# A change to a kernel

A Trainium2 kernel in raw Bass. Each change is traced through the code before it is run; then its result is given, and at the end why.

## The inputs

From the reference program:

~~~python
kernel_name = 'mk_adaln_ffn_d2_seqx_r8_23f270'
~~~

The reference program's inputs, by name, type and shape:

~~~text
x: float32 [2, 512, 128]
cond_1024: float32 [2, 128]
mask_Bx1x1xS_ff0: float32 [2, 1, 1, 512]
L0_cond_c_attn_w: float32 [128, 384]
L0_cond_c_attn_b: float32 [384]
L0_cond_c_proj_w: float32 [128, 128]
L0_cond_c_proj_b: float32 [128]
L0_cond_uk_w: float32 [128, 128]
L0_cond_uk_b: float32 [128]
L0_cond_uv_w: float32 [128, 128]
L0_cond_uv_b: float32 [128]
L0_ffn_expert_tokens: float32 [8, 128]
L0_ffn_W1: float32 [8, 128, 512]
L0_ffn_b1: float32 [8, 512]
L0_ffn_W2: float32 [8, 512, 512]
L0_ffn_b2: float32 [8, 512]
L0_ffn_W3: float32 [8, 512, 128]
L0_ffn_b3: float32 [8, 128]
L1_cond_weight: float32 [1, 128, 128, 1]
L1_ffn_gate_w: float32 [128, 8]
L1_ffn_c_fc: float32 [8, 128, 512]
L1_ffn_fc_bias: float32 [8, 1, 512]
L1_ffn_c_proj: float32 [8, 512, 128]
L1_ffn_proj_bias: float32 [8, 1, 128]
~~~

## The kernel

This version passes the check below. Parts that the changes do not touch are left out, as marked.

~~~python
from contextlib import ExitStack
import concourse.bass as bass
from concourse import mybir
ALU = mybir.AluOpType
ACT = mybir.ActivationFunctionType
F32 = mybir.dt.float32
BF16 = mybir.dt.bfloat16
F16 = mybir.dt.float16
I32 = mybir.dt.int32
U32 = mybir.dt.uint32
AX_X = mybir.AxisListType.X
P = 128
B, S, D = 2, 512, 128
R = S // P
H, HD = 16, 8
G = 4
NG = H // G
KC = S // P
E = 8
HID = 512
HC = HID // P
# ... lines 22 to 31 left out
NB = (2 * B * S + E * (P - 1)) // P
# ... lines 33 to 37 left out
W_UP = 128.0
DOWN = 1.0 / (IN_UP * W_UP)
PRODUCTS = ((0, 0), (0, 1), (1, 0))
# ... lines 41 to 49 stand in the diff
    3 * E * HC + 6, 3 * E * HC + 6 + E)
N_ROWS = ROW_IMG + B
def score_units():
# ... lines 53 to 57 left out
UNITS = score_units()
# ... lines 59 to 62 left out
def build(nc, x, cond, mask, attn_w, attn_b, proj_w, proj_b, uk_w, uk_b, uv_w, uv_b,
          et, W1, b1, W2, b2, W3, b3, l1w, gate_w, c_fc, fc_b, c_proj, pr_b, out):
    ctx = ExitStack()
    with ctx:
# ... lines 67 to 72 left out
        x0_d = dram("x0_slots", (E * SLOTS0, 2 * D), F16)
        y0_d = dram("y0_slots", (NB * P, D), F32)
        x1_d = dram("x1_slots", (DUMP1 + P, D), F32)
# ... lines 76 to 83 stand in the diff
        a_sb = sb("a_sb", [P, B, R, D])
        a16_sb = sb("a16_sb", [P, B, R, 2, D], F16)
        ident = sb("ident", [P, P])
        identh = sb("identh", [P, P], F16)
        identb = sb("identb", [P, P], BF16)
        tri = sb("tri", [P, P], BF16)
# ... lines 90 to 99 left out
        bidx = sb("bidx", [1, NB, E])
# ... lines 101 to 128 left out
        with ExitStack() as at:
# ... lines 130 to 152 left out
            onT = sb("onT", [P, B, R, P], F32, at)
            aT = sb("aT", [P, B, R, P], F32, at)
            pimg = sb("pimg", [P, 2, S], F32, at)
            mrow = sb("mrow", [3 * G, 2, S], BF16, at)
            on_sb = sb("on_sb", [P, 2, H, HD], F32, at)
            mA = sb("mA", [P, B, KC, H], F32, at)
            qa = sb("qa", [MAX_ROW, 2, G, S], BF16, at)
            ka = sb("ka", [MAX_ROW, 2, G, IMG + S], BF16, at)
            rows_sb = sb("rows_sb", [P, D], F32, at)
            proj_sb = sb("proj_sb", [P, D], F32, at)
            nrm = sb("nrm", [P, B, 8], F32, at)
            causal_a = sb("causal_a", [P, P], BF16, at)
            causal_b = sb("causal_b", [P, P], BF16, at)
            hmask = sb("hmask", [P, H], F32, at)
            v_sb = sb("v_sb", [P, B, KC, H, HD + 1], F32, at)
            vimg = sb("vimg", [P, B], F32, at)
            kimg_bd = sb("kimg_bd", [P, B, H], F32, at)
            vimg_bd = sb("vimg_bd", [P, B, H, 32], F32, at)
            simg = sb("simg", [P, B, KC, H], F32, at)
            negm = sb("negm", [P, KC, G], F32, at)
            mr = sb("mr", [P, KC, G], F32, at)
            mp = sb("mp", [P, KC, 3, G], BF16, at)
            rden = sb("rden", [P, H], F32, at)
        w3_sb = [[sb(f"w3_sb{k}{q}", [P, E * P], F16) for q in range(2)] for k in range(HC)]
        b3_sb = sb("b3_sb", [P, E * D])
        fc_sb = sb("fc_sb", [P, E, HID])
        cp_sb = sb("cp_sb", [P, E, HC, D])
        prb_sb = sb("prb_sb", [P, E, D])
        back = sb("back", [P, B, R, 2, D])
        xcT = sb("xcT", [P, B, R, P])
        with ExitStack() as f0:
# ... lines 184 to 189 stand in the diff
        tg = sb("tg", [P, 2, CT, D])
        tgT = sb("tgT", [P, 2, CAP])
        hT = sb("hT", [P, 2, HC, CAP])
        z_sb = sb("z_sb", [P, 2, CT, D])
        def sems(names):
            return [sem(n) for n in names.split()]
        (x_in, rows_in, wqkv_in, uk_in, cond_in, mask_in, misc_in, b3_in, w_up, w_hi, w_lo, w3_lo, l1w_in,
         zero_out, const_out) = sems(
# ... lines 198 to 204 stand in the diff
            "xT_done xT_ready cols_done cols_ready img_done img_ready qkv_done qkv_ready hi_ready "
            "mid_ready parts_ready v_done v_ready simg_done simg_ready vimg_done vimg_ready "
            "var_ready sqrt_ready wc_ready wcT_done wcT_ready mask_ready kbd_ready vplace_ready")
        rows_out = [sem(f"rows_out{n}") for n in range(2 * B)]
        krest_out = [sem(f"krest_out{b}") for b in range(B)]
        a_done, a_used, m_parts, s_done, exp_done, pv_done, o_ready, cnt_ready, slot_ready, tab_ready, row0_ready = sems(
            "a_done a_used m_parts s_done exp_done pv_done o_ready cnt_ready slot_ready tab_ready row0_ready")
        qka_in = [sem(f"qka_in{n}") for n in range(2)]
        qkb_in = [sem(f"qkb_in{n}") for n in range(2)]
        sent0, tx_done, xgT_ready, mm1_done, gelu1_done, h1_ready, mm2_done, gelu2_done, h2_ready, \
# ... lines 215 to 221 stand in the diff
        x1_ready, xc_done, xc_ready, lg_done, lg_ready, cnt1_ready, rank1_done, slot1_ready, dl_ready, \
            th_ready, sent1 = sems(
                "x1_ready xc_done xc_ready lg_done lg_ready cnt1_ready rank1_done slot1_ready dl_ready "
                "th_ready sent1")
        tt_done, tgT_ready, fc_done, hT_ready, z_done, z_ready, r_ready, out_sent = sems(
# ... lines 227 to 232 left out
            def step(ins):
                nonlocal steps
                steps += 1
                ins.then_inc(stepped, 1)
                eng.wait_ge(stepped, steps)
# ... lines 238 to 246 left out
        def chunk_units(kc):
            return [k + 1 for k, u in enumerate(UNITS) if u[0] == kc]
        def b_pieces():
            out = [[] for _ in range(groups + 1)]
            for c in range(groups * KC + 1):
                n, kc = divmod(c, KC)
# ... lines 253 to 263 left out
        def merged(one, two):
            at = sorted([((i + 0.5) / len(one), 0, p) for i, p in enumerate(one)]
                        + [((i + 0.5) / len(two), 1, p) for i, p in enumerate(two)], key=lambda q: q[:2])
            return [p for _, _, p in at]
        by_group = b_pieces()
        schedule = []
        for n in range(groups + LAG):
            first = a_pieces(n) if n < groups + 1 else []
            if n == groups - 1:
                first = first + tail(0)
            schedule += merged(first, by_group[n - LAG] if n >= LAG else [])
        schedule += tail(1) + [("total",)]
        a_order = [p for p in schedule if p[0] not in ("s", "pv")]
        a_at = {p: i for i, p in enumerate(a_order)}
        pair = [ctx.enter_context(nc.psum_tensor(f"pair{n}", [P, 2, 512], F32)) for n in range(2)]
        single = [ctx.enter_context(nc.psum_tensor(f"bank{n}", [P, 512], F32)) for n in range(4, 8)]
        def bank(n):
            return pair[n // 2][:, n % 2, :] if n < 4 else single[n - 4][:, :]
# ... lines 282 to 285 left out
        def p_index(n, k):
            return n * NU + k - 1
        def chunk_of(w):
# ... lines 289 to 295 stand in the diff
            _, values = nc.values_load_multi_w_load_instructions(
                tab[0:1, row, bass.ds(first, n)], engines=[eng], min_val=0,
# ... lines 298 to 313 stand in the diff
        @block.sync
        def _(sp):
            sp.dma_start(x_sb[:, :, :, :], x.rearrange("b (p r) d -> p b r d", r=R)).then_inc(x_in, 16)
            for at_row, n, src in (
                    (ROW_B1, E * HC, b1.rearrange("e (c p) -> (e c) p", p=P)),
                    (ROW_B2, E * HC, b2.rearrange("e (c p) -> (e c) p", p=P)),
                    (ROW_FC, E * HC, fc_b.rearrange("e o (c p) -> (e o c) p", p=P)),
# ... lines 321 to 327 left out
            def store_parts(b):
                for i in range(2):
# ... lines 330 to 333 left out
                    for c, m in enumerate(which):
                        sp.dma_start(rows[c * HD:(c + 1) * HD].rearrange("d h t -> h d t"),
                                     part[:, n, m, 0:width]).then_inc(rows_out[n], 16)
            sp.wait_ge(consts, 1)
# ... lines 338 to 354 left out
            def load_a(n):
# ... lines 356 to 358 left out
                sp.dma_start(qa[:, n % 2], q_rows_d[b][:, g * G:(g + 1) * G, :]).then_inc(qka_in[n % 2], 16)
                sp.dma_start(ka[:, n % 2], k_rows_d[b][0:MAX_ROW, g * G:(g + 1) * G, :]
                             ).then_inc(qka_in[n % 2], 16)
# ... lines 362 to 385 left out
            def load_block(j, c, first):
                i, s, _ = block_of(j, c)
                if later(i, 2):
                    sp.wait_ge(tx_done, i - 1)
                sp.dma_start(xg[:, s].rearrange("p q d -> p (q d)"), x0_d[bass.ds(first, P), :]
                             ).then_inc(xg_in[s], 16)
            def store_block(j, c):
                i, s, _ = block_of(j, c)
                sp.wait_ge(y_ready, i + 1)
                sp.dma_start(y0_d[bass.ds(i * P, P), :], y_sb[:, s, :]).then_inc(y_out[s], 16)
# ... lines 396 to 398 left out
            first = table(mybir.EngineType.SP, 1, 0, LEAD + 4)
            for i in range(4):
                load_block(0, i, first[i])
# ... lines 402 to 410 stand in the diff
            for i in range(REST, NB):
                if i + 4 < NB:
                    load_block(0, i + 4, first[i - REST])
# ... lines 414 to 437 left out
                sp.wait_ge(r_ready, R * (b + 1))
                sp.dma_start(out[b].rearrange("(p r) d -> p r d", r=R), x_sb[:, b]).then_inc(out_sent, 16)
            sp.wait_ge(out_sent, 16 * B)
# ... lines 441 to 454 stand in the diff
                               base=0, pattern=[[-1, P]], channel_multiplier=1)
            pool.affine_select(out=causal_a[:, :], in_=causal_a[:, :], compare_op=ALU.is_ge, fill=MASKED,
                               base=0, pattern=[[-1, P]], channel_multiplier=1)
            pool.affine_select(out=causal_b[:, :], in_=causal_b[:, :], compare_op=ALU.is_ge, fill=MASKED,
                               base=0, pattern=[[1, P]], channel_multiplier=-1)
            pool.affine_select(out=tri[:, :], in_=tri[:, :], compare_op=ALU.is_ge, fill=0.0, base=-1,
                               pattern=[[1, P]], channel_multiplier=-1)
            pool.memset(mrowone[:, :, 1:IMG], 0.0)
            step(pool.affine_select(out=hmask[:, :], in_=hmask[:, :], compare_op=ALU.is_ge, fill=0.0,
                                    base=0, pattern=[[-HD, H]], channel_multiplier=1))
            step(pool.affine_select(out=hmask[:, :], in_=hmask[:, :], compare_op=ALU.is_ge, fill=0.0,
                                    base=HD - 1, pattern=[[HD, H]], channel_multiplier=-1))
            pool.tensor_copy(hsel[:, :, 0], hmask[:, :])
            pool.affine_select(out=place[:, :, 0:HD], in_=place[:, :, 0:HD], compare_op=ALU.not_equal,
                               fill=1.0, base=0, pattern=[[-HD, H], [-1, HD]], channel_multiplier=1)
            at_one = onec[:, :, HD].rearrange("p (g j) -> p g j", j=G)
            pool.affine_select(out=at_one, in_=at_one, compare_op=ALU.not_equal, fill=1.0, base=0,
                               pattern=[[0, NG], [-32, G]], channel_multiplier=1)
            any_f = {"allow_small_or_imprecise_dtypes": True}
            pool.iota(iota_e[:, :, :], [[0, R], [1, E]], base=0, channel_multiplier=0, **any_f)
            pool.iota(base0[:, :], [[SLOTS0, E]], base=0, channel_multiplier=0, **any_f)
            pool.iota(base1[:, :], [[CAP, E]], base=0, channel_multiplier=0, **any_f)
            pool.iota(tcut[:, :, :], [[0, E], [P, SLOTS0 // P]], base=0, channel_multiplier=0, **any_f)
# ... lines 478 to 483 stand in the diff
            x1_clear = x1_d[0:DUMP1].rearrange("(p w) d -> p (w d)", p=P)
            half = DUMP1 // P * D // 2
# ... lines 486 to 489 left out
            def load_weights(n):
                if n >= W_RING:
                    pool.wait_ge(w_lo, n - W_RING + 1)
                pool.dma_start(w_ring[n % W_RING][:, :, :], w_tile(n)[0].rearrange("e p n -> p e n")
                               ).then_inc(w_in[n % W_RING], 16)
# ... lines 495 to 502 stand in the diff
                load_weights(n)
            for n in range(W_EARLY):
# ... lines 505 to 507 left out
            def dispatch(b, rows, slots, dst, signal):
                for r in range(R):
                    for k in range(2):
                        pool.indirect_dma_start(
                            dst, bass.IndirectOffsetOnAxis(ap=slots[:, k, b, r:r + 1], axis=0),
# ... lines 513 to 525 left out
            def collect(slots, src, signals):
                for b in range(B):
                    for r in range(R):
                        for k in range(2):
                            pool.indirect_dma_start(
                                back[:, b, r, k, :], None, src,
                                bass.IndirectOffsetOnAxis(ap=slots[:, k, b, r:r + 1], axis=0)
                            ).then_inc(signals[b * R + r], 16)
            for s in range(2):
                pool.wait_ge(y_out[s], 16 * ((NB - s + 1) // 2))
# ... lines 536 to 544 left out
        def _(act):
# ... lines 546 to 558 left out
            for n in range(2 * B):
                b, i = divmod(n, 2)
                w = IMG + S if i else S
                src = k32[:, b, :] if i else q32[:, b, :]
                act.wait_ge(qkv_ready, n + 1)
                act.copy(part[:, n, 0, 0:w], src).then_inc(hi_ready, 1)
                act.wait_ge(mid_ready, n + 1)
# ... lines 566 to 575 stand in the diff
                if piece[0] != "s":
                    continue
                _, n, k = piece
# ... lines 579 to 590 left out
                kc, heads, _ = UNITS[k - 1]
                width = heads * (S - kc * P)
                act.activation(p_ring[:, w % P_RING, 0:width], bank(4 + v % 3)[:, 0:width], ACT.Exp
                               ).then_inc(exp_done, 1)
            act.wait_ge(pv_done, groups * KC)
# ... lines 596 to 603 stand in the diff
                                         bias=cols[:, bass.ds(e * HC + (bias_row + c), 1)], scale=DOWN)
                ins.then_inc(done, 1)
            def gelu1(j, c, e):
                i, s, _ = block_of(j, c)
                act.wait_ge(mm1_done, i + 1)
                if later(i, 1):
                    act.wait_ge(h1_ready, i)
# ... lines 611 to 636 stand in the diff
            for e in range(E):
                for c in range(HC):
                    act.wait_ge(fc_done, e * HC + c + 1)
                    if e >= 2 and c == 0:
                        act.wait_ge(z_done, e - 1)
                    act.activation(hT[:, e % 2, c, :], bank(2 + c % 2)[:, 0:CAP], ACT.Gelu,
                                   bias=cols[:, ROW_FC + e * HC + c:ROW_FC + e * HC + c + 1]
                                   ).then_inc(hT_ready, 1)
# ... lines 645 to 651 stand in the diff
                    ins = tr(bank(b)[:, r * P:(r + 1) * P], x_sb[:, b, r, :], ident[:, :])
                ins.then_inc(xT_done, 1)
            pe.wait_ge(rows_in, 16 * 9)
            pe.wait_ge(uk_in, 32)
            tr(bank(2)[:, 0:N_ROWS], rows_sb[0:N_ROWS, :], ident[0:N_ROWS, 0:N_ROWS])
            tr(bank(2)[:, P:2 * P], uk_sb, ident[:, :])
            tr(bank(2)[:, 2 * P:3 * P], uv_sb, ident[:, :]).then_inc(cols_done, 1)
            pe.wait_ge(xT_ready, 1)
            pe.wait_ge(wqkv_in, 16)
            mm(bank(4), wqkv[:, 0:D], xT[:, 0, :], start=True, stop=True).then_inc(qkv_done, 1)
            mm(bank(5), wqkv[:, D:2 * D], xT[:, 0, :], start=True, stop=True).then_inc(qkv_done, 1)
            pe.wait_ge(cols_ready, 1)
            mm(bank(3)[:, 0:B], ukT, cols[:, ROW_IMG:ROW_IMG + B], start=True, stop=True)
            mm(bank(3)[:, B:2 * B], uvT, cols[:, ROW_IMG:ROW_IMG + B], start=True, stop=True
               ).then_inc(img_done, 1)
            pe.wait_ge(xT_ready, 2)
            mm(bank(6), wqkv[:, 0:D], xT[:, 1, :], start=True, stop=True).then_inc(qkv_done, 1)
            mm(bank(7), wqkv[:, D:2 * D], xT[:, 1, :], start=True, stop=True).then_inc(qkv_done, 1)
            for b in range(B):
                for kc in range(KC):
# ... lines 672 to 677 stand in the diff
                    ins = mm(bank(3)[:, g * P:(g + 1) * P],
                             hsel[:, g * G:(g + 1) * G, :].rearrange("p h c -> p (h c)"),
                             vplace[:, g * G:(g + 1) * G, :].rearrange("p h c -> p (h c)"),
# ... lines 681 to 683 left out
            for b in range(B):
                pe.wait_ge(qkv_ready, 2 * b + 1)
                for t in range(KC):
                    at_c = (b * KC + t) * H
                    ins = mm(bank(2)[:, at_c:at_c + H], q32[:, b, t * P:(t + 1) * P], kimg_bd[:, b, :],
# ... lines 689 to 692 left out
            for b in range(B):
                ins = tr(bank(3)[:, b * P:(b + 1) * P], wc_sb[:, b, :], ident[:, :])
# ... lines 695 to 699 left out
            def score(n, t, hp):
                b, g = divmod(n, NG)
                pe.wait_ge(qka_in[n % 2], 32 * (n // 2 + 1))
                n_keys = (t + 1) * P
                for i in range(2):
                    j = 2 * hp + i
                    to = a_bank(("score", n, t, hp))[:, i, :]
                    mm(to[:, 0:n_keys], qa[:, n % 2, j, t * P:(t + 1) * P],
# ... lines 708 to 730 left out
            def values(n, kc):
# ... lines 732 to 739 left out
                for k in chunk_units(kc):
                    _, heads, j0 = UNITS[k - 1]
# ... lines 742 to 748 left out
            for piece in schedule:
# ... lines 750 to 786 left out
                elif kind == "route":
                    b, = arg
                    pe.wait_ge(a_used, a_at[("aT", b)] + 1)
                    for r in range(R):
                        ins = mm(to[:, r * E:(r + 1) * E], aT[:, b, r, :], cols[:, ROW_ET:ROW_ET + E],
                                 start=True, stop=True)
                elif kind == "count":
                    b, = arg
                    pe.wait_ge(cnt_ready, b + 1)
                    ins = mm(to[:, 0:E], tri[:, :], cntb[:, 0, b, :], start=True, stop=(b == 0))
                    for b_ in range(b):
                        ins = mm(to[:, 0:E], onesb[:, :], cntb[:, 0, b_, :], start=False, stop=(b_ == b - 1))
                else:
                    for b in range(B):
                        ins = mm(to[:, 0:E], onesb[:, :], cntb[:, 0, b, :], start=(b == 0), stop=(b == B - 1))
                ins.then_inc(a_done, 1)
            def transpose_x(j, c):
                i, s, turn = block_of(j, c)
                pe.wait_ge(xg_in[s], 16 * (turn + 1))
                if later(i, 1):
                    pe.wait_ge(xgT_ready, i)
                to = bank(0).bitcast(F16)
                for q in range(2):
                    ins = tr(to[:, q * P:(q + 1) * P], xg[:, s, q, :], identh[:, :])
                ins.then_inc(tx_done, 1)
            def first_layer(j, c, e):
                i, s, _ = block_of(j, c)
                pe.wait_ge(xgT_ready, i + 1)
                if later(i, 2):
                    pe.wait_ge(gelu1_done, i - 1)
                for m in range(HC):
                    for n, (wq, xq) in enumerate(PRODUCTS):
                        ins = mm(bank(1 + s)[:, m * P:(m + 1) * P], w1_sb[m][wq][:, bass.ds(e * P, P)],
                                 xgT[:, s, xq, :], start=(n == 0), stop=(n == len(PRODUCTS) - 1))
                ins.then_inc(mm1_done, 1)
# ... lines 822 to 836 stand in the diff
                if later(i, 1):
                    pe.wait_ge(y_ready, i)
                for k in range(HC):
                    for n, (wq, hq) in enumerate(PRODUCTS):
                        ins = mm(bank(5)[:, 0:D], h2[:, s, hq, k * P:(k + 1) * P],
                                 w3_sb[k][wq][:, bass.ds(e * P, P)], start=(k == 0 and n == 0),
                                 stop=(k == HC - 1 and n == len(PRODUCTS) - 1))
                ins.then_inc(mm3_done, 1)
# ... lines 845 to 876 stand in the diff
                b, r = divmod(q, R)
                pe.wait_ge(x1_ready, q + 1)
                if q >= 2:
                    pe.wait_ge(xc_ready, q - 1)
                mm(bank(q % 2)[:, 0:D], wcT_sb[:, b, :], x_sb[:, b, r, :], start=True, stop=True)
                mm(bank(q % 2)[:, D:2 * D], x_sb[:, b, r, :], wcT_sb[:, b, :], start=True, stop=True
                   ).then_inc(xc_done, 1)
                if q:
                    pe.wait_ge(xc_ready, q)
                    ins = mm(bank(2)[:, (q - 1) * E:q * E], xcT[:, (q - 1) // R, (q - 1) % R, :],
                             gate_sb[:, :], start=True, stop=True)
            pe.wait_ge(xc_ready, B * R)
            mm(bank(2)[:, (B * R - 1) * E:B * R * E], xcT[:, B - 1, R - 1, :], gate_sb[:, :], start=True,
# ... lines 890 to 892 left out
            for n in range(2 * B):
                to = bank(3)[:, n * E:(n + 1) * E]
                ins = mm(to, tri[:, :], c1[:, n, :], start=True, stop=(n == 0))
                for before in range(n):
                    ins = mm(to, onesb[:, :], c1[:, before, :], start=False, stop=(before == n - 1))
            ins.then_inc(rank1_done, 1)
            def transpose_t(e):
# ... lines 900 to 902 left out
                for c in range(CT):
                    k = P if c < CT - 1 else LAST
                    ins = tr(bank(e % 2)[:, c * P:c * P + k], tg[0:k, e % 2, c, :], ident[0:k, 0:k])
# ... lines 906 to 914 left out
            def project(e):
                pe.wait_ge(hT_ready, (e + 1) * HC)
# ... lines 917 to 935 left out
        def _(dve):
            step = stepper(dve, dve_step)
            tt, ts, copy = dve.tensor_tensor, dve.tensor_scalar, dve.tensor_copy
            dve.memset(zeros, 0.0).then_inc(zeroed, 1)
# ... lines 940 to 952 left out
            tt(mpart[:, 2, :], mres[:, :], mpart[:, 1, :], ALU.subtract).then_inc(mask_ready, 1)
# ... lines 954 to 958 left out
            copy(cols[:, :], bank(2)[:, 0:N_ROWS])
            copy(ukT, bank(2)[:, P:2 * P])
            copy(uvT, bank(2)[:, 2 * P:3 * P]).then_inc(cols_ready, 1)
            dve.wait_ge(cols_ready, 1)
            def qkv(n):
                b, i = divmod(n, 2)
                dve.wait_ge(qkv_done, n + 1)
                if i == 0:
                    ts(q32[:, b, :], bank(4 + n), cols[:, ROW_QKV:ROW_QKV + 1], SM_SCALE, ALU.add, ALU.mult
# ... lines 968 to 971 left out
            def residue(n):
                b, i = divmod(n, 2)
# ... lines 974 to 976 left out
                tt(res[:, i, 0:w], src, part[:, n, 0, 0:w], ALU.subtract).then_inc(mid_ready, 1)
            def last_part(n):
                b, i = divmod(n, 2)
                w = IMG + S if i else S
                dve.wait_ge(act_step, n + 1)
                tt(part[:, n, 2, 0:w], res[:, i, 0:w], part[:, n, 1, 0:w], ALU.subtract
# ... lines 983 to 985 left out
            dve.memset(k32[:, :, 0:IMG], 0.0)
            step(ts(vimg[:, :], bank(3)[:, B:2 * B], cols[:, ROW_UV:ROW_UV + 1], None, ALU.add))
            step(ts(k32[:, :, 0], bank(3)[:, 0:B], cols[:, ROW_UK:ROW_UK + 1], None, ALU.add))
            qkv(1)
            residue(0)
            for b in range(B):
                ins = ts(kimg_bd[:, b, :], hmask[:, :], k32[:, b, 0:1], None, ALU.mult)
            ins.then_inc(kbd_ready, 1)
            dve.wait_ge(consts, 1)
            last_part(0)
            residue(1)
            ts(vplace, place, vimg[:, 0:1], None, ALU.mult).then_inc(vplace_ready, 1)
            qkv(2)
            last_part(1)
# ... lines 1000 to 1008 left out
            ts(vplace, place, vimg[:, 1:2], None, ALU.mult).then_inc(vplace_ready, 1)
# ... lines 1010 to 1012 left out
            step(tt(nrm[:, :, 4], nrm[:, :, 3], nrm[:, :, 3], ALU.mult))
            step(tt(nrm[:, :, 5], nrm[:, :, 4], nrm[:, :, 1], ALU.mult))
            step(ts(nrm[:, :, 6], nrm[:, :, 5], -0.5, 1.5, ALU.mult, ALU.add))
            step(tt(nrm[:, :, 7], nrm[:, :, 6], nrm[:, :, 3], ALU.mult))
            last_part(2)
            residue(3)
            for b in range(B):
                ins = ts(wc_sb[:, b, :], wc_sb[:, b, :], nrm[:, b, 7:8], None, ALU.mult)
# ... lines 1021 to 1026 left out
            copy(simg[:, :, :, :].rearrange("p b t h -> p (b t h)"), bank(2)[:, 0:B * KC * H]
                 ).then_inc(simg_ready, 1)
            dve.wait_ge(wcT_done, 1)
            copy(wcT_sb[:, :, :].rearrange("p b i -> p (b i)"), bank(3)[:, 0:B * P]).then_inc(wcT_ready, 1)
            dve.wait_ge(simg_ready, 1)
            def maxima(n):
# ... lines 1033 to 1042 left out
                tt(mp[:, :, 2, :], mr[:, :, :], mp[:, :, 1, :], ALU.subtract).then_inc(m_parts, 1)
# ... lines 1044 to 1055 left out
            for piece in schedule:
# ... lines 1057 to 1059 left out
                if kind == "pv":
                    n, kc = arg
                    if kc == KC - 1:
# ... lines 1063 to 1065 left out
                        copy(o_sb[:, n % O_RING, :], bank(7)).then_inc(o_ready, 1)
# ... lines 1067 to 1077 left out
                elif kind == "maxT":
# ... lines 1079 to 1081 left out
                    copy(mrow[:, n % 2, :], flat.bitcast(BF16)[0:3 * G, 0:S]).then_inc(a_used, 1)
# ... lines 1083 to 1090 left out
                elif kind == "onT":
                    b, r = arg
                    copy(onT[:, b, r, :], flat[:, 0:P]).then_inc(a_used, 1)
# ... lines 1094 to 1107 left out
                elif kind == "route":
                    b, = arg
                    copy(lg[:, b].rearrange("p r e -> p (r e)"), flat[:, 0:R * E]).then_inc(a_used, 1)
# ... lines 1111 to 1115 left out
                    copy(cntb[:, 0, b, :], cnt[:, 0, b, :]).then_inc(cnt_ready, 1)
                elif kind == "count":
# ... lines 1118 to 1126 left out
                    copy(slot0[:, :, b, :], slot_f[:, :, b, :]).then_inc(slot_ready, 1)
                else:
# ... lines 1129 to 1138 left out
                    step(tt(endblk[:, :, :], ended[:, :, :],
                            nblk[0:1, :].rearrange("p (o e) -> p o e", o=1).broadcast_to(wide), ALU.mult))
                    dve.tensor_reduce(tabf[:, 0, :], ended[:, :, :], AX_X, ALU.add)
                    step(dve.tensor_reduce(tabf[:, 1, :], endblk[:, :, :], AX_X, ALU.add))
                    step(tt(tabf[:, 2, :], bidx[:, :, 0], tabf[:, 1, :], ALU.subtract))
                    step(ts(tabf[:, 3, :], tabf[:, 2, :], float(P), None, ALU.mult))
                    step(dve.scalar_tensor_tensor(out=tabf[:, 4, :], in0=tabf[:, 0, :], scalar=float(SLOTS0),
                                                  in1=tabf[:, 3, :], op0=ALU.mult, op1=ALU.add))
# ... lines 1147 to 1149 left out
                    step(tt(shift[:, :], cumb[:, :], nblk[:, :], ALU.subtract))
                    step(dve.scalar_tensor_tensor(out=shift[:, :], in0=shift[:, :], scalar=float(P),
                                                  in1=base0[:, :], op0=ALU.mult, op1=ALU.subtract))
                    for k in range(2):
                        for b in range(B):
                            ins = tt(pick[:, k, b], oh[:, k, b],
                                     shift[:, :].rearrange("p (o e) -> p o e", o=1).broadcast_to([P, R, E]),
                                     ALU.mult)
# ... lines 1158 to 1164 left out
            def copy_x(j, c):
                i, s, _ = block_of(j, c)
                dve.wait_ge(tx_done, i + 1)
                if later(i, 2):
# ... lines 1169 to 1174 stand in the diff
                if later(i, 2):
                    dve.wait_ge(mm2_done, i - 1)
                ts(h1[:, s, 0, :], h32[:, 0], IN_UP, None, ALU.mult).then_inc(hi1_ready, 1)
                dve.wait_ge(hi1_ready, i + 1)
                dve.scalar_tensor_tensor(out=h1[:, s, 1, :], in0=h32[:, 0], scalar=IN_UP, in1=h1[:, s, 0, :],
                                         op0=ALU.mult, op1=ALU.subtract).then_inc(h1_ready, 1)
            def split_2(j, c):
                i, s, _ = block_of(j, c)
                dve.wait_ge(gelu2_done, i + 1)
                if later(i, 2):
                    dve.wait_ge(mm3_done, i - 1)
                ts(h2[:, s, 0, :], h32[:, 1], IN_UP, None, ALU.mult).then_inc(hi2_ready, 1)
                dve.wait_ge(hi2_ready, i + 1)
                dve.scalar_tensor_tensor(out=h2[:, s, 1, :], in0=h32[:, 1], scalar=IN_UP, in1=h2[:, s, 0, :],
                                         op0=ALU.mult, op1=ALU.subtract).then_inc(h2_ready, 1)
            def result(j, c, e):
                i, s, turn = block_of(j, c)
                dve.wait_ge(mm3_done, i + 1)
                if later(i, 2):
                    dve.wait_ge(y_out[s], 16 * turn)
                dve.scalar_tensor_tensor(out=y_sb[:, s, :], in0=bank(5)[:, 0:D], scalar=DOWN,
                                         in1=b3_sb[:, bass.ds(e * D, D)], op0=ALU.mult, op1=ALU.add
                                         ).then_inc(y_ready, 1)
# ... lines 1198 to 1205 stand in the diff
            of = table(mybir.EngineType.DVE, 0, 0, LEAD)
# ... lines 1207 to 1231 stand in the diff
            for q in range(B * R):
                b, r = divmod(q, R)
                dve.wait_ge(back_in[q], 32)
                step(tt(back[:, b, r, 0, :], back[:, b, r, 0, :], back[:, b, r, 1, :], ALU.add))
                dve.scalar_tensor_tensor(out=x_sb[:, b, r, :], in0=back[:, b, r, 0, :], scalar=0.5,
                                         in1=x_sb[:, b, r, :], op0=ALU.mult, op1=ALU.add
                                         ).then_inc(x1_ready, 1)
                if q:
                    give_xc = divmod(q - 1, R)
                    dve.wait_ge(xc_done, q)
                    copy(a_sb[:, give_xc[0], give_xc[1], :], bank((q - 1) % 2)[:, 0:D])
                    copy(xcT[:, give_xc[0], give_xc[1], :], bank((q - 1) % 2)[:, D:2 * D]
                         ).then_inc(xc_ready, 1)
            dve.wait_ge(xc_done, B * R)
            copy(a_sb[:, B - 1, R - 1, :], bank((B * R - 1) % 2)[:, 0:D])
            copy(xcT[:, B - 1, R - 1, :], bank((B * R - 1) % 2)[:, D:2 * D]).then_inc(xc_ready, 1)
            dve.wait_ge(lg_done, 1)
            step(copy(lg[:, :, :, :].rearrange("p b r e -> p (b r e)"), bank(2)[:, 0:B * R * E]))
# ... lines 1250 to 1253 left out
            copy(cntb[:, :, :, :], cnt[:, :, :, :]).then_inc(cnt1_ready, 1)
            tt(dl[:, :, :], top_v[:, :, :, 0], top_v[:, :, :, 1], ALU.subtract).then_inc(dl_ready, 1)
# ... lines 1256 to 1258 left out
            step(copy(by_kb[:, :, 0, :], bank(3)[:, 0:2 * B * E].rearrange("p (q e) -> p q e", e=E)))
# ... lines 1260 to 1278 left out
            def copy_t(e):
                dve.wait_ge(tt_done, e + 1)
                if e >= 2:
                    dve.wait_ge(fc_done, (e - 1) * HC)
                copy(tgT[:, e % 2, :], bank(e % 2)[:, 0:CAP]).then_inc(tgT_ready, 1)
# ... lines 1284 to 1299 left out
            for q in range(B * R):
# ... lines 1301 to 1305 left out
                dve.scalar_tensor_tensor(out=x_sb[:, b, r, :], in0=back[:, b, r, 1, :],
                                         scalar=p_sb[:, 1, b, r:r + 1], in1=x_sb[:, b, r, :],
                                         op0=ALU.mult, op1=ALU.add).then_inc(r_ready, 1)
# ... lines 1309 to 1331 left out
~~~

## The check

Each version is built for the chip and then run in the instruction-level simulator with its race detector on. The run must end, and the outputs must be finite and agree with the reference within bounds. A version can fail by a data race, a semaphore race, a deadlock, NaN or inf, wrong values, a read of memory that it has not written, or a refusal by the build. The simulator fills memory that was never written with NaN and refuses most reads of bytes that still belong to an earlier tile.

## Change 1, to the kernel above

~~~diff
--- before.py
+++ after.py
@@ -41,9 +41,9 @@
 W_TILES = HC * HC + 2 * HC
 W_EARLY = HC * HC + HC
 W_RING = 4
-LEAD = 3
-PAIRS = (NB - LEAD - 4) // 2
-REST = LEAD + 2 * PAIRS
+LEAD, UNROLL = 3, 4
+LOOPS = (NB - LEAD - 4) // UNROLL
+REST = LEAD + LOOPS * UNROLL
 DUMP1 = E * CAP
 ROW_B1, ROW_B2, ROW_FC, ROW_QKV, ROW_PROJ, ROW_UK, ROW_UV, ROW_ET, ROW_IMG = (
     0, E * HC, 2 * E * HC, 3 * E * HC, 3 * E * HC + 3, 3 * E * HC + 4, 3 * E * HC + 5,
@@ -76,8 +76,7 @@
         y1_d = dram("y1_slots", (DUMP1 + P, D), F32)
         def sb(name, shape, dt=F32, stack=ctx):
             return stack.enter_context(nc.sbuf_tensor(name, shape, dt))
-        w2_sb = [[[sb(f"w2_sb{k}{m}{q}", [P, E * P], F16) for q in range(2)] for m in range(HC)]
-                 for k in range(HC)]
+        w2_sb = [[sb(f"w2_sb{k}{q}", [P, E * HID], F16) for q in range(2)] for k in range(HC)]
         w1_sb = [[sb(f"w1_sb{m}{q}", [P, E * P], F16) for q in range(2)] for m in range(HC)]
         w_ring = [sb(f"w_ring{n}", [P, E, P]) for n in range(W_RING)]
         x_sb = sb("x_sb", [P, B, R, D])
@@ -184,6 +183,7 @@
             xg = sb("xg", [P, 2, 2, D], F16, f0)
             xgT = sb("xgT", [P, 2, 2, P], F16, f0)
             h32 = sb("h32", [P, 2, HID], F32, f0)
+            z32 = sb("z32", [P, HID], F32, f0)
             h1 = sb("h1", [P, 2, 2, HID], F16, f0)
             h2 = sb("h2", [P, 2, 2, HID], F16, f0)
             y_sb = sb("y_sb", [P, 2, D], F32, f0)
@@ -198,7 +198,8 @@
             "x_in rows_in wqkv_in uk_in cond_in mask_in misc_in b3_in w_up w_hi w_lo w3_lo l1w_in "
             "zero_out const_out")
         w_in = [sem(f"w_in{n}") for n in range(W_RING)]
-        pool_step, dve_step, act_step, consts, zeroed = sems("pool_step dve_step act_step consts zeroed")
+        pool_step, dve_step, act_step, ident_ready, consts, zeroed = sems(
+            "pool_step dve_step act_step ident_ready consts zeroed")
         (xT_done, xT_ready, cols_done, cols_ready, img_done, img_ready, qkv_done, qkv_ready, hi_ready,
          mid_ready, parts_ready, v_done, v_ready, simg_done, simg_ready, vimg_done, vimg_ready,
          var_ready, sqrt_ready, wc_ready, wcT_done, wcT_ready, mask_ready, kbd_ready, vplace_ready) = sems(
@@ -215,7 +216,7 @@
             mm3_done, y_ready = sems(
                 "sent0 tx_done xgT_ready mm1_done gelu1_done h1_ready mm2_done gelu2_done h2_ready "
                 "mm3_done y_ready")
-        hi1_ready, hi2_ready = sems("hi1_ready hi2_ready")
+        hi1_ready, hi2_ready, z_copied, tz_done = sems("hi1_ready hi2_ready z_copied tz_done")
         xg_in = [sem(f"xg_in{n}") for n in range(2)]
         y_out = [sem(f"y_out{n}") for n in range(2)]
         back_in = [sem(f"back_in{n}") for n in range(B * R)]
@@ -289,7 +290,7 @@
             n, k = divmod(w, NU)
             return n * KC + UNITS[k][0]
         def block_of(j, c):
-            return 2 * j + c, c % 2, j + c // 2
+            return UNROLL * j + c, c % 2, UNROLL // 2 * j + c // 2
         def later(count, least):
             return not isinstance(count, int) or count >= least
         def table(eng, row, first, n):
@@ -298,16 +299,16 @@
                 max_val=(E - 1) if row == 0 else E * SLOTS0 - P,
                 skip_runtime_bounds_check_because="the table's values are clamped when it is made")
             return values
-        w2_tiles = [(k, m) for k in range(HC) for m in range(HC)]
         def w_tile(n):
             cols_of = lambda c: slice(c * P, (c + 1) * P)
+            by_expert = lambda t, at: t[:, :].rearrange("p (e n) -> p e n", e=E)[:, :, at]
             if n < HC * HC:
-                k, m = w2_tiles[n]
-                return W2[:, cols_of(k), cols_of(m)], w2_sb[k][m]
+                k, m = divmod(n, HC)
+                return W2[:, cols_of(k), cols_of(m)], [by_expert(t, cols_of(m)) for t in w2_sb[k]]
+            k = (n - HC * HC) % HC
             if n < HC * HC + HC:
-                return W1[:, :, cols_of(n - HC * HC)], w1_sb[n - HC * HC]
-            k = n - HC * HC - HC
-            return W3[:, cols_of(k), :], w3_sb[k]
+                return W1[:, :, cols_of(k)], [by_expert(t, cols_of(0)) for t in w1_sb[k]]
+            return W3[:, cols_of(k), :], [by_expert(t, cols_of(0)) for t in w3_sb[k]]
         width = ZERO_COLS // D
         n_clear = E * SLOTS0 // P // width + 4
         block = ctx.enter_context(nc.Block())
@@ -402,9 +403,9 @@
             for i in range(LEAD):
                 load_block(0, i + 4, first[i + 4])
                 store_block(0, i)
-            with sp.Fori(0, PAIRS) as j:
-                first = table(mybir.EngineType.SP, 1, 2 * j + (LEAD + 4), 2)
-                for n in range(2):
+            with sp.Fori(0, LOOPS) as j:
+                first = table(mybir.EngineType.SP, 1, UNROLL * j + (LEAD + 4), UNROLL)
+                for n in range(UNROLL):
                     load_block(j, LEAD + n + 4, first[n])
                     store_block(j, LEAD + n)
             first = table(mybir.EngineType.SP, 1, REST + 4, NB - REST - 4) if REST + 4 < NB else ()
@@ -441,14 +442,15 @@
         @block.gpsimd
         def _(pool):
             step = stepper(pool, pool_step)
-            for t, v in ((ident, 0.0), (identb, 0.0), (identh, 0.0), (causal_a, 0.0), (causal_b, 0.0), (tri, 1.0),
+            step(pool.memset(ident[:, :], 0.0))
+            pool.affine_select(out=ident[:, :], in_=ident[:, :], compare_op=ALU.not_equal, fill=1.0, base=0,
+                               pattern=[[-1, P]], channel_multiplier=1).then_inc(ident_ready, 1)
+            for t, v in ((identb, 0.0), (identh, 0.0), (causal_a, 0.0), (causal_b, 0.0), (tri, 1.0),
                          (onesb, 1.0), (hmask, 1.0)):
                 last = pool.memset(t[:, :], v)
             pool.memset(mrowzero[:, :, :], 0.0)
             pool.memset(mrowone[:, :, :], 1.0)
             step(pool.memset(early[:, 0:3], 0.0))
-            pool.affine_select(out=ident[:, :], in_=ident[:, :], compare_op=ALU.not_equal, fill=1.0, base=0,
-                               pattern=[[-1, P]], channel_multiplier=1)
             pool.affine_select(out=identb[:, :], in_=identb[:, :], compare_op=ALU.not_equal, fill=1.0,
                                base=0, pattern=[[-1, P]], channel_multiplier=1)
             pool.affine_select(out=identh[:, :], in_=identh[:, :], compare_op=ALU.not_equal, fill=1.0,
@@ -478,6 +480,7 @@
             pool.iota(bidx[:, :, :], [[1, NB], [0, E]], base=0, channel_multiplier=0, **any_f)
             pool.iota(dump[:, :], [[0, 1]], base=DUMP1, channel_multiplier=1, **any_f).then_inc(consts, 1)
             pool.wait_ge(zeroed, 1)
+            pool.wait_ge(qka_in[1], 32)
             x0_clear = x0_d.rearrange("(n p w) d -> n p (w d)", p=P, w=width)
             for n in range(E * SLOTS0 // P // width):
                 pool.dma_start(x0_clear[n], zeros.bitcast(F16)).then_inc(zero_out, 16)
@@ -495,8 +498,8 @@
             def low_part(n):
                 pool.wait_ge(w_hi, n + 1)
                 _, (hi, lo) = w_tile(n)
-                pool.tensor_tensor(lo[:, :], w_ring[n % W_RING][:, :, :].rearrange("p e n -> p (e n)"),
-                                   hi[:, :], ALU.subtract).then_inc(w_lo, 1)
+                pool.tensor_tensor(lo, w_ring[n % W_RING][:, :, :],
+                                   hi, ALU.subtract).then_inc(w_lo, 1)
                 if n + W_RING < W_TILES:
                     load_weights(n + W_RING)
             for n in range(W_RING):
@@ -566,10 +569,10 @@
                 act.copy(part[:, n, 1, 0:w], res[:, i, 0:w]).then_inc(act_step, 1)
             def high_part(n):
                 act.wait_ge(w_in[n % W_RING], 16 * (n // W_RING + 1))
-                tile = w_ring[n % W_RING][:, :, :].rearrange("p e n -> p (e n)")
+                tile = w_ring[n % W_RING][:, :, :]
                 act.activation(tile, tile, ACT.Copy, scale=W_UP).then_inc(w_up, 1)
                 act.wait_ge(w_up, n + 1)
-                act.copy(w_tile(n)[1][0][:, :], tile).then_inc(w_hi, 1)
+                act.copy(w_tile(n)[1][0], tile).then_inc(w_hi, 1)
             act.wait_ge(zero_out, 16 * n_clear)
             act.wait_ge(parts_ready, 2 * B)
             for piece in schedule:
@@ -596,8 +599,8 @@
             act.wait_ge(a_done, a_at[("on", B - 1, R - 1)] + 1)
             for n in range(W_EARLY, W_TILES):
                 act.wait_ge(w_in[n % W_RING], 16 * (n // W_RING + 1))
-                tile = w_ring[n % W_RING][:, :, :].rearrange("p e n -> p (e n)")
-                act.activation(w_tile(n)[1][0][:, :], tile, ACT.Copy, scale=W_UP).then_inc(w_hi, 1)
+                tile = w_ring[n % W_RING][:, :, :]
+                act.activation(w_tile(n)[1][0], tile, ACT.Copy, scale=W_UP).then_inc(w_hi, 1)
             def hidden_units(i, e, got, to, bias_row, done):
                 for c in range(HC):
                     ins = act.activation(to[:, c * P:(c + 1) * P], got[:, c * P:(c + 1) * P], ACT.Gelu,
@@ -611,26 +614,27 @@
                 hidden_units(i, e, bank(1 + s), h32[:, 0], ROW_B1, gelu1_done)
             def gelu2(j, c, e):
                 i, s, _ = block_of(j, c)
-                act.wait_ge(mm2_done, i + 1)
+                act.wait_ge(tz_done, i + 1)
                 if later(i, 1):
                     act.wait_ge(h2_ready, i)
-                hidden_units(i, e, bank(3 + s), h32[:, 1], ROW_B2, gelu2_done)
+                hidden_units(i, e, bank(4), h32[:, 1], ROW_B2, gelu2_done)
             act.wait_ge(tab_ready, 1)
             act.wait_ge(a_used, len(a_order))
-            of = table(mybir.EngineType.Activation, 0, 0, LEAD + 1)
+            of = table(mybir.EngineType.Activation, 0, 0, LEAD + 2)
             gelu1(0, 0, of[0])
+            gelu1(0, 1, of[1])
             for i in range(LEAD):
-                gelu1(0, i + 1, of[i + 1])
+                gelu1(0, i + 2, of[i + 2])
                 gelu2(0, i, of[i])
-            with act.Fori(0, PAIRS) as j:
-                of = table(mybir.EngineType.Activation, 0, 2 * j + LEAD, 3)
-                for n in range(2):
-                    gelu1(j, LEAD + n + 1, of[n + 1])
+            with act.Fori(0, LOOPS) as j:
+                of = table(mybir.EngineType.Activation, 0, UNROLL * j + LEAD, UNROLL + 2)
+                for n in range(UNROLL):
+                    gelu1(j, LEAD + n + 2, of[n + 2])
                     gelu2(j, LEAD + n, of[n])
             of = table(mybir.EngineType.Activation, 0, REST, NB - REST)
             for i in range(REST, NB):
-                if i + 1 < NB:
-                    gelu1(0, i + 1, of[i + 1 - REST])
+                if i + 2 < NB:
+                    gelu1(0, i + 2, of[i + 2 - REST])
                 gelu2(0, i, of[i - REST])
             act.wait_ge(dl_ready, 1)
             act.activation(th[:, :, :], dl[:, :, :], ACT.Tanh, scale=0.5).then_inc(th_ready, 1)
@@ -645,7 +649,7 @@
         @block.tensor
         def _(pe):
             mm, tr = pe.matmul, pe.transpose
-            pe.wait_ge(consts, 1)
+            pe.wait_ge(ident_ready, 1)
             pe.wait_ge(x_in, 16)
             for b in range(B):
                 for r in range(R):
@@ -672,6 +676,7 @@
                     ins = mm(bank(b)[:, kc * P:(kc + 1) * P], xT[:, b, kc * P:(kc + 1) * P],
                              wqkv[:, 2 * D:3 * D], start=True, stop=True)
                 ins.then_inc(v_done, 1)
+            pe.wait_ge(consts, 1)
             for b in range(B):
                 pe.wait_ge(vplace_ready, b + 1)
                 for g in range(NG):
@@ -822,15 +827,21 @@
             def second_layer(j, c, e):
                 i, s, _ = block_of(j, c)
                 pe.wait_ge(h1_ready, i + 1)
-                if later(i, 2):
-                    pe.wait_ge(gelu2_done, i - 1)
+                if later(i, 1):
+                    pe.wait_ge(z_copied, i)
+                for k in range(HC):
+                    for n, (wq, hq) in enumerate(PRODUCTS):
+                        ins = mm(bank(3), h1[:, s, hq, k * P:(k + 1) * P], w2_sb[k][wq][:, bass.ds(e * HID, HID)],
+                                 start=(k == 0 and n == 0), stop=(k == HC - 1 and n == len(PRODUCTS) - 1))
+                ins.then_inc(mm2_done, 1)
+            def transpose_z(j, c):
+                i, _, _ = block_of(j, c)
+                pe.wait_ge(z_copied, i + 1)
+                if later(i, 1):
+                    pe.wait_ge(gelu2_done, i)
                 for m in range(HC):
-                    for k in range(HC):
-                        for n, (wq, hq) in enumerate(PRODUCTS):
-                            ins = mm(bank(3 + s)[:, m * P:(m + 1) * P], w2_sb[k][m][wq][:, bass.ds(e * P, P)],
-                                     h1[:, s, hq, k * P:(k + 1) * P], start=(k == 0 and n == 0),
-                                     stop=(k == HC - 1 and n == len(PRODUCTS) - 1))
-                ins.then_inc(mm2_done, 1)
+                    ins = tr(bank(4)[:, m * P:(m + 1) * P], z32[:, m * P:(m + 1) * P], ident[:, :])
+                ins.then_inc(tz_done, 1)
             def third_layer(j, c, e):
                 i, s, _ = block_of(j, c)
                 pe.wait_ge(h2_ready, i + 1)
@@ -845,32 +856,37 @@
             pe.wait_ge(tab_ready, 1)
             pe.wait_ge(a_used, len(a_order))
             pe.wait_ge(w_lo, W_EARLY)
-            of = table(mybir.EngineType.PE, 0, 0, LEAD + 1)
+            of = table(mybir.EngineType.PE, 0, 0, LEAD + 2)
             transpose_x(0, 0)
             transpose_x(0, 1)
             first_layer(0, 0, of[0])
+            transpose_x(0, 2)
+            first_layer(0, 1, of[1])
             for i in range(LEAD):
-                transpose_x(0, i + 2)
-                first_layer(0, i + 1, of[i + 1])
                 second_layer(0, i, of[i])
+                first_layer(0, i + 2, of[i + 2])
+                transpose_x(0, i + 3)
+                transpose_z(0, i)
                 if i == 0:
                     pe.wait_ge(w3_lo, HC)
                 if i:
                     third_layer(0, i - 1, of[i - 1])
-            with pe.Fori(0, PAIRS) as j:
-                of = table(mybir.EngineType.PE, 0, 2 * j + (LEAD - 1), 4)
-                for n in range(2):
-                    transpose_x(j, LEAD + n + 2)
-                    first_layer(j, LEAD + n + 1, of[n + 2])
+            with pe.Fori(0, LOOPS) as j:
+                of = table(mybir.EngineType.PE, 0, UNROLL * j + (LEAD - 1), UNROLL + 3)
+                for n in range(UNROLL):
                     second_layer(j, LEAD + n, of[n + 1])
+                    first_layer(j, LEAD + n + 2, of[n + 3])
+                    transpose_x(j, LEAD + n + 3)
+                    transpose_z(j, LEAD + n)
                     third_layer(j, LEAD + n - 1, of[n])
             of = table(mybir.EngineType.PE, 0, REST - 1, NB - REST + 1)
             for i in range(REST, NB):
+                second_layer(0, i, of[i + 1 - REST])
                 if i + 2 < NB:
-                    transpose_x(0, i + 2)
-                if i + 1 < NB:
-                    first_layer(0, i + 1, of[i + 2 - REST])
-                second_layer(0, i, of[i + 1 - REST])
+                    first_layer(0, i + 2, of[i + 3 - REST])
+                if i + 3 < NB:
+                    transpose_x(0, i + 3)
+                transpose_z(0, i)
                 third_layer(0, i - 1, of[i - REST])
             third_layer(0, NB - 1, of[NB - REST])
             for q in range(B * R):
@@ -1169,6 +1185,12 @@
                     dve.wait_ge(mm1_done, i - 1)
                 copy(xgT[:, s].rearrange("p q n -> p (q n)"), bank(0).bitcast(F16)[:, 0:2 * P]
                      ).then_inc(xgT_ready, 1)
+            def copy_z(j, c):
+                i, _, _ = block_of(j, c)
+                dve.wait_ge(mm2_done, i + 1)
+                if later(i, 1):
+                    dve.wait_ge(tz_done, i)
+                copy(z32[:, :], bank(3)).then_inc(z_copied, 1)
             def split_1(j, c):
                 i, s, _ = block_of(j, c)
                 dve.wait_ge(gelu1_done, i + 1)
@@ -1198,8 +1220,7 @@
             for n in range(W_EARLY, W_TILES):
                 dve.wait_ge(w_hi, n + 1)
                 _, (hi, lo) = w_tile(n)
-                dve.scalar_tensor_tensor(out=lo[:, :], in0=w_ring[n % W_RING][:, :, :].rearrange(
-                    "p e n -> p (e n)"), scalar=W_UP, in1=hi[:, :], op0=ALU.mult, op1=ALU.subtract
+                dve.scalar_tensor_tensor(out=lo, in0=w_ring[n % W_RING][:, :, :], scalar=W_UP, in1=hi, op0=ALU.mult, op1=ALU.subtract
                     ).then_inc(w3_lo, 1)
             dve.wait_ge(tab_ready, 1)
             dve.wait_ge(b3_in, 16)
@@ -1207,25 +1228,30 @@
             copy_x(0, 0)
             copy_x(0, 1)
             split_1(0, 0)
+            copy_x(0, 2)
+            split_1(0, 1)
             for i in range(LEAD):
-                copy_x(0, i + 2)
-                split_1(0, i + 1)
+                copy_z(0, i)
+                copy_x(0, i + 3)
+                split_1(0, i + 2)
                 if i:
                     result(0, i - 1, of[i - 1])
                 split_2(0, i)
-            with dve.Fori(0, PAIRS) as j:
-                of = table(mybir.EngineType.DVE, 0, 2 * j + (LEAD - 1), 2)
-                for n in range(2):
-                    copy_x(j, LEAD + n + 2)
-                    split_1(j, LEAD + n + 1)
+            with dve.Fori(0, LOOPS) as j:
+                of = table(mybir.EngineType.DVE, 0, UNROLL * j + (LEAD - 1), UNROLL)
+                for n in range(UNROLL):
+                    copy_z(j, LEAD + n)
+                    copy_x(j, LEAD + n + 3)
+                    split_1(j, LEAD + n + 2)
                     result(j, LEAD + n - 1, of[n])
                     split_2(j, LEAD + n)
             of = table(mybir.EngineType.DVE, 0, REST - 1, NB - REST + 1)
             for i in range(REST, NB):
+                copy_z(0, i)
+                if i + 3 < NB:
+                    copy_x(0, i + 3)
                 if i + 2 < NB:
-                    copy_x(0, i + 2)
-                if i + 1 < NB:
-                    split_1(0, i + 1)
+                    split_1(0, i + 2)
                 result(0, i - 1, of[i - REST])
                 split_2(0, i)
             result(0, NB - 1, of[NB - REST])
~~~

### Trace

1. The diff, in order.
 - Constants: `UNROLL = 4`, `LOOPS`, `REST`.
 - `w2_sb` goes from 32 tiles of [P, 1024] to 8 of [P, 4096] F16. `z32` (2 KiB per partition) joins the `f0` stack.
 - New semaphores `ident_ready`, `z_copied`, `tz_done`. `block_of` is scaled by `UNROLL`. `w_tile` returns 3-D views.
 - SP, ACT, PE and DVE block loops run four blocks per trip.
 - Pool builds `ident` first and signals `ident_ready`. It also waits on `qka_in[1]` before clearing DRAM.
 - `low_part`, `high_part` and the W3 splits take 3-D operands.
 - `gelu2` waits on `tz_done` and reads bank 4.
 - PE starts on `ident_ready`; its `consts` wait moves to before the `vplace` matmuls.
 - `second_layer` writes bank 3 with 512 columns; `transpose_z` and `copy_z` are new.

2. Counts. `NB` = (2048 + 1016) // 128 = 23. `LOOPS` = 16 // 4 = 4 and `REST` = 19. `block_of(j, c)` gives i = 4j + c, parity c % 2 and turn 2j + c // 2, which equals i // 2. SP loads 7..22 in the loop, and its last table starts at 19 with 4 entries. PE at j = 3 reads entries 14..20 and ACT reads 15..20. All lie below 23.

3. Indices. On PE, `of[n + 1]` is entry 4j + 3 + n, the block of `second_layer`; `of[n + 3]` is the block of `first_layer` two ahead; `of[n]` is one behind. Transposes cover 0, 1, 2, then 3..5, 6..21 and finally 22. First layers cover 0, 1, 2..4, 5..20, 21, 22. The ACT and DVE sequences match them.

4. Weights. `w2_sb[k]` holds expert e at e*512, with hidden columns m*128 inside. `second_layer` computes out[token, m] with `h1` as stationary and 512 moving columns, so fp32 output fills exactly one bank. W2's total stays 64 KiB. For W1, n = 16..19 gives k = 0..3, and for W3, n = 20..23 gives k = 0..3. The 3-D SBUF views have equal shapes [128, 8, 128] and keep the partition in dim 0. Transposing z restores [hidden, token], so the per-partition bias in `hidden_units` still fits.

5. Is `z32` or bank 3 overwritten too soon? `copy_z(i)` waits for `mm2_done` >= i + 1 and `tz_done` >= i, so transpose i - 1 has finished reading `z32`. `second_layer(i)` waits for `z_copied` >= i. `transpose_z(i)` waits for `z_copied` >= i + 1 and `gelu2_done` >= i, which frees bank 4. Each single buffer has both directions closed, and no two engines meet in one bank.

6. Can the new order lock? For i = 0, PE needs `h1_ready` 1. DVE gives it after `gelu1(0)`, and its next `copy_x(0, 2)` needs `tx_done` 3 and `mm1_done` 1, both supplied in PE's prologue. In a middle step i = 10, `first_layer(12)` needs `xgT_ready` 13 and `gelu1_done` 11; `transpose_x(13)` needs load 13, issued by SP before store 9. `result(9)` needs `third_layer(9)`, reached after `transpose_z(10)`, whose `copy_z(10)` already precedes `result(9)` on DVE. At i = 22 only second, transpose, third and their partners remain. No cycle appears.

7. Does `pool.wait_ge(qka_in[1], 32)` lock? ACT waits for `zero_out` only after its part copies, while `load_a(1)` uses the stored rows. The waits inside `load_a` and SP lines 338 to 354 are left out; no printed line makes `load_a(1)` depend on the clears. Later increments of `qka_in[1]` start above 32, assuming the slot is reused only after its first load was consumed.

8. The `consts` move. PE's first transposes need only `ident`. It is memset, stepped, selected, and signalled by the select itself, so that read is closed. PE's `hsel` and `place`-derived operands come after the moved wait.

9. Who else was covered by the old PE wait? DVE contains `ins = ts(kimg_bd[:, b, :], hmask[:, :], k32[:, b, 0:1], None, ALU.mult)`, and only after that `dve.wait_ge(consts, 1)`. `hmask` is written by Pool: `memset(t[:, :], v)` with 1.0, then two `affine_select` calls under `step`, which raises `pool_step`, a counter for Pool itself. The outward signal is `consts`, on the last iota.

10. Was this read ordered before? DVE reaches it after consuming bank 2 (`cols`), bank 3 (`vimg`, `k32`) and `qkv_done`, all produced by PE. PE had passed `consts` at its head, so those semaphores carried Pool's writes to DVE. After the change PE reaches them holding only `ident_ready`, signalled before `hmask` is even memset. The chain through PE is gone.

11. Could another chain restore it? `residue(0)` needs `hi_ready` from ACT, itself waiting on `qkv_ready` from DVE; that carries nothing from Pool on printed lines. PE's `rows_in` loads are issued by SP before `sp.wait_ge(consts, 1)`, as is `x_in`. The issue points of `wqkv_in` and `uk_in` are left out: were they SP DMAs after its `consts` wait, the order would survive. ACT's opening lines 546 to 558 are left out too. No printed line provides an edge, and the explicit DVE wait stands after the read.

12. Other reads on DVE before its `consts` wait: `last_part` and `vplace` come after it, and `mask` work reads no Pool constant on printed lines. `hmask` is the only exposed name. The Trainium skill's overview says the engines run independently and synchronise only through semaphores, so a Pool write and a Vector read with no semaphore path are unordered.

13. Weighing. The block pipeline closes in indices, buffers and order. The fault left is the read of `hmask` by DVE against Pool's memset and selects, exposed when PE's initial `consts` wait moved. It comes early in the run. The remaining doubt is a hidden load gated by `consts`. The forecast is a data race on `hmask`.

Verdict before the run: it fails with a data race (chance of passing: 32 in 100).

### Result

The version failed with a data race.

~~~text
RaceCondition: Single-core race (core 0)
READ(hmask) without proper synchronization with prior op WRITE(hmask) which is Pool instruction #25, but this READ is only synchronized with Pool instructions through #7.
Prior Instruction I-441 :  PL TensorScalarAffineSelect wait:S[pool_step]>=3 out=[dt.float32@hmask_set:[[16, 128], [1, 16]]] in=[R[Pool_zero], dt.float32@hmask_set:[[16, 128], [1, 16]]] base=7 pattern=[[8, 16]] channel_multiplier=-1 compare_op=AluOpType.is_ge fill_value=nan  update:S[pool_step]++1
Current Instruction I-4732 : DVE TensorScalarPtr out=[dt.float32@kimg_bd_set:[[32, 128], [1, 16]]] in=[dt.float32@hmask_set:[[16, 128], [1, 16]], dt.float32@k32_set:[[1088, 128], [1, 1]]] op0=AluOpType.mult reverse0=False op1=AluOpType.bypass reverse1=False apply_transpose=False is_tensor_scalar_addr=False is_scalar_tensor_tensor=False is_tensor_tensor_scan=False negate_second_output=False 
~~~

## Trying a fix

Steps 9 and 10 found it: I-4732 is DVE's `kimg_bd` product; I-441, Pool #25, is the `base=7` select on `hmask`, while DVE is covered only through Pool #7. Moving DVE's own `consts` wait above that loop supplies the edge without delaying PE's `ident_ready` start.

~~~diff
--- before.py
+++ after.py
@@ -1005,8 +1005,8 @@
             qkv(1)
             residue(0)
+            dve.wait_ge(consts, 1)
             for b in range(B):
                 ins = ts(kimg_bd[:, b, :], hmask[:, :], k32[:, b, 0:1], None, ALU.mult)
             ins.then_inc(kbd_ready, 1)
-            dve.wait_ge(consts, 1)
             last_part(0)
             residue(1)
~~~

Pool raises `consts` on its last iota, after both `hmask` selects, so the wait covers every constant DVE reads from there on. Pool's printed lines before that iota wait on nothing from DVE, so no cycle is added, and no count or space changes. The remaining risk is a later fault that this early race hid: another reader in the left-out lines, the new `qka_in[1]` wait, or the four-block pipeline. A pass is likely. Chance of passing: 80 in 100.

The patched version passed the check.

The run confirms that DVE's earlier `consts` wait closes the race, and the check finds no later fault behind it; the patched version was not run on a chip. This cures the fault and keeps PE's early start. It gives up letting DVE form `kimg_bd` during Pool's remaining constant work. A semaphore of its own on the second `hmask` select, waited on by DVE, would be a narrower order; no run tested that.

## Why change 1 failed

The deciding rule, which the Trainium skill's architecture overview states and the message applies, is that separate engines are ordered only through semaphores. Before the change, PE's wait at its head protected the read, since DVE consumed PE's results. The overview calls unsynchronised access to the same memory a real hazard, so a chip could form `kimg_bd` from an unfinished mask (not run).

The trace in hindsight. The forecast was right, and by the true cause. Steps 9 and 10 decided it, and both hold. The result settles the doubt in step 11: the left-out issue points of `wqkv_in` and `uk_in` and ACT's opening lines supply no edge that covers `hmask`. Step 12's claim that `hmask` is the only exposed name rested partly on left-out lines; the patched version's pass supports it. That pass also shows that the added `qka_in[1]` wait, which step 7 judged partly on left-out lines, does not lock in the simulator.

To carry over. When a wait on one engine is narrowed or moved later, list the other engines that received its ordering through that engine's semaphores, and check each of their accesses to the guarded bytes that neither a wait of their own nor another semaphore path still orders.
